# A change to a kernel

A Trainium2 kernel in raw Bass. Each change is traced through the code before it is run; then its result is given, and at the end why.

## The kernel

This version passes the check below. Parts that the changes do not touch are left out, as marked.

~~~python
from contextlib import ExitStack
import numpy as np
import concourse.bass as bass
from concourse import mybir
F32 = mybir.dt.float32
F32R = mybir.dt.float32r
I32 = mybir.dt.int32
ALU = mybir.AluOpType
ACT = mybir.ActivationFunctionType
AX = mybir.AxisListType.X
P = 128
TG = 4
GR = TG * P
HEADS = 8
BLOCKS = P // HEADS
EPS = 1e-5
BIG = 1e30
NODES = 50000
class Step:
    def __init__(self, k, off, turn=2):
        self.k, self.off, self.turn = k, off, turn
    def __add__(self, d):
        return Step(self.k, self.off + d, self.turn)
    def __sub__(self, d):
        return Step(self.k, self.off - d, self.turn)
    @property
    def n(self):
        return self.turn * self.k + self.off
    def before(self, bufs):
        return (self.turn // bufs) * self.k + self.off // bufs
    @property
    def half(self):
        return self.before(2)
    @property
    def par(self):
        return self.off % 2
    def exists(self, count):
        return not isinstance(self.n, int) or 0 <= self.n < count
def chunks(j):
    return [Step(j.k, 2 * j.off + q, 2 * j.turn) for q in range(2)]
def wait_count(eng, sem, count):
    if not (isinstance(count, int) and count <= 0):
        eng.wait_ge(sem, count)
AB = 4
# ... lines 45 to 51 stand in the diff
RO = 4
ENDS_KEPT = 4
SPLITS = 9
NB = 4
TURN_AT = (1, 8)
RSTD_AT = (14, 26, 78)
STATS2_AT = 12
RELU2_AT = 26
def steps(eng, body, first, last, lo, hi, turn=2):
    for s in range(first, lo):
        body(Step(0, s, turn))
    if hi > lo:
        with eng.Fori(lo // turn, hi // turn) as k:
            for s in range(turn):
                body(Step(k, s, turn))
    for s in range(max(lo, hi), last):
        body(Step(0, s, turn))
def build(nc, x, ends_cols, next_cols, type_cols, weight_cols, dst_line, w_src_t, w_dst_t,
          att_src, att_dst, bias, g1, b1, g2, b2, g1_cols, b1_cols, w1_t, ffn_b1_cols, w2_t, ffn_b2, out):
    NROWS, D = x.shape
    NT = NODES // P + 1
    NG = (NT + TG - 1) // TG
    NR = NT * P
    NCH = next_cols.shape[1]
    EP = NCH * P
    BW = EP // BLOCKS
    NPAIR = NCH // 2
    C = D // HEADS
    KC = D // P
    F = w1_t.shape[1]
    MF = F // P
    SC = 2 * HEADS
    WV = D + 2 * SC
    EMPTY = EP
    SQ = 32
# ... lines 87 to 95 stand in the diff
    s_type = nc.dram_tensor("s_type", (EP, 1), I32, kind="Internal").ap()
    s_weight = nc.dram_tensor("s_weight", (EP, 1), I32, kind="Internal").ap()
    h_rows = [nc.dram_tensor(f"h_rows_{i}", (GR, D), F32, kind="Internal").ap() for i in range(2)]
    z_rows = [nc.dram_tensor(f"z_rows_{i}", (GR, D), F32, kind="Internal").ap() for i in range(2)]
    x_tiles = x[0:NR].rearrange("(p t) d -> p t d", p=P)
    out_tiles = out[0:NR].rearrange("(p t) d -> p t d", p=P)
    line_row = line.rearrange("e o -> o e")
    with ExitStack() as ctx:
        def sb(name, shape, dt=F32):
            return ctx.enter_context(nc.sbuf_tensor(name, shape, dt))
        def sem(name):
            return ctx.enter_context(nc.semaphore(name))
# ... lines 108 to 116 left out
        node_rows = sb("node_rows", [P, NT], I32)
# ... lines 118 to 135 left out
        arena = sb("arena", [P, ARENA])
        used = [0]
        def part(dims, dt=None):
            n = int(np.prod(dims))
            a = arena[:, used[0]:used[0] + n]
            used[0] += n
            assert used[0] <= ARENA
            if dt is not None:
                a = a.bitcast(dt)
            if len(dims) == 2:
                a = a.rearrange("p (a b) -> p a b", a=dims[0])
            if len(dims) == 3:
                a = a.rearrange("p (a b c) -> p a b c", a=dims[0], b=dims[1])
            return a
        edge_ends = part([NCH, 2], I32)
        src_i, dst_i = edge_ends[:, :, 0], edge_ends[:, :, 1]
        next_i, type_i = part([NCH], I32), part([NCH], I32)
        ew, type_1, type_0, last = (part([NCH]) for _ in range(4))
        dst_f = part([NCH + 1])
# ... lines 155 to 161 stand in the diff
        chunk_base, place_trash = part([1]), part([1])
        chunk_i, fix_pos = part([2], I32), part([1], I32)
        line_ch = part([P + 2], I32)
        line_f = part([P + 2])
        bounds = part([3, NCH])
        firsts, lasts, befores = (bounds[:, n, :] for n in range(3))
        up, down = part([NCH]), part([NCH])
        starts_here, whole, fin_keep, gin_keep = (part([NCH]) for _ in range(4))
        fin_new, gin_new, fin, gin = (part([NCH]) for _ in range(4))
        in_first, in_last, not_first, not_last = (part([P]) for _ in range(4))
# ... lines 172 to 178 stand in the diff
        base = part([4, D])
        msg_late = arena[:, edges_end:edges_end + (SB - SBN) * 2 * D].rearrange("p (a b) -> p a b", b=D)
        assert edges_end + (SB - SBN) * 2 * D <= used[0]
        both = part([2 * NCH, HEADS])
        alpha, own = both[:, 0:NCH, :], both[:, NCH:2 * NCH, :]
        soft = part([NCH, HEADS])
        records_at = used[0]
        cand, scan_a, scan_b = (part([HEADS, P]) for _ in range(3))
        prob = part([2 * HEADS, P])
        rec_out = arena[:, records_at:records_at + 2 * RO * D].rearrange("p (a b) -> p a b", a=2 * RO)
# ... lines 189 to 195 stand in the diff
        used[0] = edges_end
        w_src, w_dst = part([KC, D]), part([KC, D])
        att = part([4, D])
        att_prod = part([D])
        proj_f = part([KC, 2 * SC])
        used[0] = edges_end
        all_dst, all_num = part([EP], I32), part([BW], I32)
        w1, w2, w_lift = part([KC, F]), part([MF, D]), part([KC, D])
        cmp_a = xb[:, 0, :, :].rearrange("p t d -> p (t d)")[:, 0:BW]
        cmp_b = xb[:, 1, :, :].rearrange("p t d -> p (t d)")[:, 0:BW]
        counts = h[:, 0, 0, 0:2 * BLOCKS]
        number_f = h[:, 0, 1, 0:NCH]
        rank_f = h[:, 0, 2, 0:NCH]
# ... lines 209 to 214 stand in the diff
        y, z = part([TG, D]), part([TG, D])
        res = part([2, TG, D])
        u = part([TG, D])
        ob = part([2, TG, D])
        y_stat, y_mv = part([TG, 6]), part([TG, 2])
# ... lines 220 to 222 left out
        hq, zq = part([NQ, KC * SQ]), part([NQ, KC * SQ])
        h_t, z_t = part([KC, GR]), part([KC, GR])
        def pb(name):
            return ctx.enter_context(nc.psum_tensor(name, [P, 2, 512], F32))
        ps_t, ps_x, ps_f, ps_a = pb("ps_t"), pb("ps_x"), pb("ps_f"), pb("ps_a")
        (weights_in, rows_in, cols_in, consts, setup_step, hidden_in, hidden_pe, hidden_made, proj_hi_ready, weights_split, line_in,
         flag_sum, flag_pe, flag_done, all_in, num_ready, rank_step, ranked, moved_copied, sorted_out, sorted_in, in_order,
# ... lines 230 to 236 stand in the diff
         x_res_ready, res_part, res_ready, f_done, act_hi_ready, act_f_ready, act_lo_ready, act_used,
         h_stored, z_stored, h_quarters, z_quarters, h_turned, z_turned,
         u_ready, u_stats, u_prepared, u_scaled, out_step, out_ready) = (sem(n) for n in """
         weights_in rows_in cols_in consts setup_step hidden_in hidden_pe hidden_made proj_hi_ready weights_split line_in
         flag_sum flag_pe flag_done all_in num_ready rank_step ranked moved_copied sorted_out sorted_in in_order
# ... lines 242 to 248 stand in the diff
         x_res_ready res_part res_ready f_done act_hi_ready act_f_ready act_lo_ready act_used
         h_stored z_stored h_quarters z_quarters h_turned z_turned
         u_ready u_stats u_prepared u_scaled out_step out_ready""".split())
        def sem_pair(name):
            return [sem(f"{name}_{i}") for i in range(2)]
        rec_in, stored = (sem_pair(n) for n in ("rec_in", "stored"))
# ... lines 255 to 261 stand in the diff
            b = f.off % XB
            return xb[:, b, :, :] if b < XK else xb_early[:, b - XK, :, :]
        def wide(a, dims):
            return a.to_broadcast(dims)
        def records_stored(eng):
            for i in range(RO):
                eng.wait_ge(agg_stored[i], 16 * ((NPAIR + RO - 1 - i) // RO))
        def loaded(j):
            b = j.off % SB
            return msg_soon[:, 2 * b:2 * b + 2, :] if b < SBN else msg_late[:, 2 * (b - SBN):2 * (b - SBN) + 2, :]
        def load_ends(eng, c):
            to = 2 * (NPAIR - ENDS_KEPT)
            eng.dma_start(fix_ends[c:to:2, :, :], sums[0:EP].rearrange("(j p c) d -> c j p d", p=P, c=2)[c][0:NPAIR - ENDS_KEPT, 0:P:P - 1, :]).then_inc(fix_in, 16)
        def by_quarter(a):
            return a.rearrange("p (q b f) -> p q b f", q=QS, b=KC)
        def by_half(a):
            return a.rearrange("p (b q f) -> p q b f", q=QS, b=KC)
        def acc(i):
            return ps_a if i.par == 0 else ps_t
        def tiles(g):
            return min(TG, NT - TG * g.n)
        def node_buf(g):
            return (g.off + NPAIR) % NB
        def front_stats(eng, f):
# ... lines 286 to 290 left out
            for t in range(TG):
                eng.bn_aggr(mv[:, f.off % 4, t, :], stat[:, t, :]).then_inc(x_stats, 1)
# ... lines 293 to 315 left out
        def front_relu(eng, f):
            eng.wait_ge(x_scaled, f.n // 2 + 1)
            wait_count(eng, xt_turned, KC * (f.n - 1))
            for t in range(TG):
                eng.activation(h[:, f.par, t, :], gather_buf(f)[:, t, :], ACT.Relu,
                               bias=shift[:, f.off % 4, t:t + 1], scale=rstd[:, f.off % 4, t:t + 1]).then_inc(h_ready, 1)
# ... lines 322 to 334 left out
        def front_lo(eng, f):
            wait_count(eng, xs_done, TG * (f.n - 1))
            for k in range(KC):
                eng.wait_ge(xt_hi, KC * f.n + k + 1)
                eng.tensor_tensor(zt[1][:, f.par, k, :], ps_t[:, k, :], zt[0][:, f.par, k, :].bitcast(F32),
                                  ALU.subtract).then_inc(xt_lo, 1)
        def front_project(eng, f, t, c1):
            if t == 0:
                eng.wait_ge(xt_lo, KC * f.n + KC)
            if t < 2:
                wait_count(eng, xs_out, 2 * (f.n - 1) + 1)
                to = ps_x[:, t, 0:c1]
            else:
                wait_count(eng, msg_made, 2 * (f.n - 2) + t - 1)
                wait_count(eng, xs_out, 2 * (f.n - 1))
                to = (ps_f if f.par == 0 else ps_a)[:, t - 2, 0:c1]
            n = 0
            for k in range(KC):
                for a, b in ((0, 0), (0, 1), (1, 0)):
                    ins = eng.matmul(to, zt[a][:, f.par, k, t * P:(t + 1) * P],
# ... lines 355 to 362 left out
        def _(sp):
# ... lines 364 to 368 left out
            def quarter(q):
                return slice(SQ * q, SQ * q + SQ)
            def rows_of(a, q):
                return a.rearrange("(q b f) n -> q f b n", q=QS, b=KC)[q]
            def cols_of(a, q):
                return a.rearrange("o (q b f) -> q f (b o)", q=QS, b=KC)[q]
            for q in range(QS):
# ... lines 376 to 379 left out
            for q in range(QS):
                sp.dma_start(w_lift[quarter(q)], rows_of(w_src_t, q)).then_inc(rows_in, 16)
                sp.dma_start(g1_col[quarter(q)], cols_of(g1, q), allow_slow_non_contiguous=True).then_inc(rows_in, 16)
            for n, a in enumerate((bias, g1, b1, g2, b2, ffn_b2)):
                sp.dma_start(rows[:, n, :], a.to_broadcast([P, D])).then_inc(rows_in, 16)
            sp.wait_ge(line_in, 16)
            sp.wait_ge(in_order, 1)
            sp.dma_start(line_ch[0:NCH, :], bass.AP(line.tensor, 0, [[P, NCH], [1, P + 2]])).then_inc(line_ch_in, 16)
# ... lines 388 to 395 stand in the diff
                    sp.wait_ge(h_ready, TG * (NPAIR - NB + g.n + 1))
                wait_count(sp, nh_ready, TG * (g.n - NB + 1))
                sp.sem_inc(sp_gate, 1)
                wait_count(sp, x_res_ready, g.n - NB + 1)
                sp.dma_start(xb[:, b, 0:tiles(g), :], x_tiles[:, bass.ds(TG * g.n, tiles(g)), :]).then_inc(x_in[b], 16)
            def pair(j):
# ... lines 402 to 404 left out
                sp.dma_start(msgs.rearrange("(j p c) d -> j p c d", p=P, c=2)[j.n],
                             msg_out[:, j.off % MB, :, :]).then_inc(msg_stored[j.off % MB], 16)
# ... lines 407 to 409 left out
            steps(sp, pair, 0, NPAIR, *PAIR_LOOP)
            def load_pair(j):
                if not j.exists(NPAIR):
                    return
                b = j.off % SB
# ... lines 415 to 420 left out
                wait_count(sp, agg_done, j.n + 1 - SB)
                sp.dma_start(loaded(j), msgs.rearrange("(j p c) d -> j p c d", p=P, c=2)[j.n]).then_inc(msg_loaded[b // 2], 16)
            def sum_pair(j):
# ... lines 424 to 426 left out
                b = 2 * (j.off % RO)
# ... lines 428 to 432 left out
                sp.wait_ge(rec_made, j.n + 1)
                if j.n >= NPAIR - ENDS_KEPT:
                    for c in range(2):
                        sp.dma_start(fix_ends[2 * j.n + c:2 * j.n + c + 1, :, :], rec_out[0:P:P - 1, b + c, :]).then_inc(fix_in, 16)
                sp.dma_start(sums[0:EP].rearrange("(j p c) d -> j p c d", p=P, c=2)[j.n],
                             rec_out[:, b:b + 2, :]).then_inc(agg_stored[j.off % RO], 16)
            steps(sp, sum_pair, 1 - SB, NPAIR, *SUM_LOOP)
            def quarters(n, tile, rows_n, stored_n, landed, turned, to):
# ... lines 441 to 444 left out
                for q in range(QS):
                    sp.dma_start(to[SQ * q:SQ * q + SQ, :, :], rows_n[n % 2].rearrange("(j n) (q e) -> q n j e", n=SQ, q=QS)[q]).then_inc(landed, 16)
            def nodes(i):
# ... lines 448 to 456 left out
                if o.exists(NG):
                    sp.wait_ge(out_ready, o.n + 1)
                    sp.dma_start(out_tiles[:, bass.ds(TG * o.n, tiles(o)), :], ob[:, o.par, 0:tiles(o), :]).then_inc(stored[o.par], 16)
            steps(sp, nodes, -1, NG + 1, *NODE_LOOP)
# ... lines 461 to 464 left out
        def _(pool):
            pool.memset(ident[:, :], 0.0).then_inc(consts, 1)
            pool.memset(ones[:, :], 1.0).then_inc(consts, 1)
            pool.memset(eps[:, :], EPS).then_inc(consts, 1)
            pool.memset(minus_half[:, :], -0.5).then_inc(consts, 1)
            pool.memset(node_rows[:, :], EMPTY).then_inc(empty_set, 1)
            pool.iota(target_i, pattern=[[P, NCH]], base=0, channel_multiplier=1).then_inc(consts, 1)
            pool.iota(place_i.rearrange("p (j c) -> p j c", c=2), pattern=[[2 * P, NPAIR], [1, 2]], base=0, channel_multiplier=2).then_inc(consts, 1)
            pool.iota(chunk_i[:, 0:1], pattern=[[1, 1]], base=0, channel_multiplier=1).then_inc(consts, 1)
# ... lines 474 to 480 stand in the diff
                               pattern=[[1, NCH]], channel_multiplier=-1).then_inc(consts, 1)
            pool.affine_select(out=lower, in_=bounds[:, 1, :], compare_op=ALU.is_gt, fill=0.0, base=0,
                               pattern=[[-1, NCH]], channel_multiplier=1).then_inc(consts, 1)
            pool.wait_ge(flag_done, 1)
            pool.wait_ge(line_in, 16)
            pool.wait_ge(cols_in, 16 * 4)
            disorder = pool.value_load(flag_i[0:1, 0:1], min_val=0, max_val=EP)
            with pool.If(disorder > 0):
                pool.wait_ge(weights_split, 2 * KC)
                pool.dma_start(all_dst, line_row[0:1, 1:EP + 1].to_broadcast([P, EP])).then_inc(all_in, 16)
                pool.iota(all_num, pattern=[[1, BW]], base=0, channel_multiplier=0).then_inc(num_ready, 1)
# ... lines 492 to 494 left out
                with pool.Fori(0, NCH) as c:
                    for n, a in enumerate((rank_i, rank1_i, src_i, dst_i, type_i, ew.bitcast(I32))):
                        pool.tensor_copy(moved[:, n:n + 1], a[:, bass.ds(c, 1)]).then_inc(moved_copied, 1)
                    pool.wait_ge(moved_copied, 6 * c + 6)
                    pool.sem_inc(pool_gate, 1)
                    for to, at, n in ((s_src, 0, 2), (line, 1, 3), (s_type, 0, 4), (s_weight, 0, 5)):
                        pool.indirect_dma_start(to, bass.IndirectOffsetOnAxis(ap=moved[:, at:at + 1], axis=0),
# ... lines 502 to 504 left out
                for to, of in ((src_i, s_src), (dst_i, line[1:EP + 1]), (next_i, line[2:EP + 2]), (type_i, s_type),
                               (ew.bitcast(I32), s_weight)):
                    pool.dma_start(to, of.rearrange("(c p) o -> p (c o)", p=P), allow_slow_non_contiguous=True).then_inc(sorted_in, 16)
                pool.wait_ge(sorted_in, 16 * 5)
            pool.memset(flag_f, 0.0).then_inc(in_order, 1)
            def gather(j):
                if not j.exists(NPAIR):
                    return
                b = j.off % XB
                for t in range(TG):
                    wait_count(pool, h_ready, TG * (j.n - XB) + t + 1)
                    at = edge_ends[:, 2 * j.n + t % 2, 1 - t // 2:2 - t // 2]
                    pool.indirect_dma_start(gather_buf(j)[:, t, :], None, x,
                                            bass.IndirectOffsetOnAxis(ap=at, axis=0)).then_inc(gathered[b], 16)
# ... lines 519 to 528 stand in the diff
                wait_count(pool, nh_ready, TG * (g.n - 1))
                pool.tensor_tensor(n_rstd[:, g.par, :], n_var[:, g.par, :], minus_half[:, 0:TG], ALU.pow).then_inc(n_pow, 1)
                pool.wait_ge(n_pow, g.n + 1)
                pool.tensor_tensor(n_shift[:, g.par, :], n_mm[:, g.par, :], n_rstd[:, g.par, :], ALU.mult).then_inc(n_scaled, 1)
            def pair(j):
                gather(j)
# ... lines 535 to 547 stand in the diff
                pool.sem_inc(pool_gate, 1)
                for t in range(tiles(g)):
                    at = node_rows[:, TG * g.n + t:TG * g.n + t + 1]
                    pool.indirect_dma_start(rec[:, g.par, t, :], None, sums,
                                            bass.IndirectOffsetOnAxis(ap=at, axis=0)).then_inc(rec_in[g.par], 16)
            def first_rstd(n):
# ... lines 554 to 561 left out
            def input_residual(n):
                b = node_buf(n)
                pool.wait_ge(x_in[b], 16 * (n.before(NB) + 1))
                wait_count(pool, out_ready, n.n - NB + 1)
                pool.tensor_tensor(x_res[:, n.off % NB], xb[:, b, :, :], wide(rows[:, 4:5, :], [P, TG, D]), ALU.add).then_inc(x_res_ready, 1)
            def first_residual(n):
                pool.wait_ge(z_ready, n.n + 1)
                wait_count(pool, u_ready, 2 * (n.n - 1))
                if n.n == 0:
                    for t in range(TG):
                        ins = pool.tensor_tensor(by_quarter(res[:, n.par, t, :]), by_half(z[:, t, :]), by_quarter(rows[:, 1, :]), ALU.mult)
# ... lines 573 to 577 left out
            def input_lo(a):
                pool.wait_ge(nt_hi, KC * a.n + KC)
                pool.tensor_tensor(xt[1][:, :, :], h_t, xt[0][:, :, :].bitcast(F32), ALU.subtract).then_inc(nt_lo, KC)
            def z_rest(n):
                pool.wait_ge(zt_hi, KC * n.n + KC)
                pool.tensor_tensor(zt[1][:, n.par, :, :], z_t, zt[0][:, n.par, :, :].bitcast(F32), ALU.subtract).then_inc(zt_lo, KC)
# ... lines 584 to 604 left out
                if n.n > 1 and n.exists(NG):
                    z_rest(n)
            input_residual(Step(0, 0, 4))
            pool.wait_ge(fix_made, 1)
            records_stored(pool)
            pool.wait_ge(empty_stored, 16)
# ... lines 611 to 617 stand in the diff
            steps(pool, nodes, -1, NG + 1, *NODE_LOOP)
        @block.scalar
        def _(act):
            act.dma_start(w_src, w_src_t.rearrange("(k p) n -> p k n", p=P)).then_inc(weights_in, 16)
# ... lines 622 to 628 stand in the diff
            for k in range(KC):
                act.wait_ge(setup_step, 8 * k + 8)
                act.copy(proj[0][:, k, D:WV], proj_f[:, k, :]).then_inc(proj_hi_ready, 1)
            def ffn_hi():
                act.wait_ge(setup_step, 16 + KC + 1 + D // SQ)
                for k in range(KC):
# ... lines 635 to 638 left out
            def pair(j):
# ... lines 640 to 646 left out
                if j.exists(NPAIR):
                    act.wait_ge(xs_done, TG * j.n + 2)
                    wait_count(act, msg_made, 2 * (j.n - 1))
                    act.copy(base[:, 2 * j.par:2 * j.par + 2, :], ps_x[:, :, 0:D])
# ... lines 651 to 655 left out
            steps(act, pair, -4, NPAIR, *PAIR_LOOP)
            def input_relu(a):
# ... lines 658 to 660 left out
                for t in range(TG):
                    to, of = h[:, a.par, t, :], xb[:, node_buf(a), t, :]
                    act.activation(by_half(to) if a.n < 2 else to, by_quarter(of) if a.n < 2 else of, ACT.Relu,
# ... lines 664 to 669 left out
            act.activation(prob[0:NCH], prob[0:NCH], ACT.Exp).then_inc(exp_ready, 1)
            act.activation(unread[:, :], ones[:, :], ACT.Gelu)
            def equals(j):
                act.wait_ge(line_turned, j.n + 1)
                wait_count(act, agg_done, j.n - 1)
                two = slice(2 * j.par, 2 * j.par + 2)
                for q in range(2):
                    act.activation(distance[:, 2 * j.par + q, :], ps_f[:, j.par, q * P:(q + 1) * P], ACT.Abs,
                                   bias=minus_dst[:, 2 * j.n + q:2 * j.n + q + 1], scale=1.0).then_inc(distance_made, 1)
                act.wait_ge(distance_made, 2 * j.n + 2)
                act.activation(eq[:, two, :], distance[:, two, :], ACT.Relu, bias=ones[:, :], scale=-1.0).then_inc(eq_ready, 1)
# ... lines 681 to 695 left out
            def first_norm(n):
# ... lines 697 to 700 left out
                for t in range(TG):
                    to, of = z[:, t, :], y[:, t, :]
                    ins = act.activation(by_half(to) if n.n == 0 else to, by_quarter(of) if n.n == 0 else of, ACT.Identity, bias=y_shift[:, t:t + 1],
# ... lines 704 to 732 left out
            def sum_pair(j):
# ... lines 734 to 736 left out
                if j.n == RELU2_AT:
                    input_relu(Step(0, 2, 4))
            act.wait_ge(masks_made, 1)
            steps(act, sum_pair, 0, NPAIR, *SUM_LOOP)
            steps(act, nodes, -1, NG, *NODE_LOOP)
        @block.vector
        def _(dve):
            def link(ins, s, n):
# ... lines 745 to 752 stand in the diff
            dve.tensor_copy(flag_i[0:1, :], ps_a[0:1, 0, 0:1]).then_inc(flag_done, 1)
            dve.wait_ge(weights_in, 16 * 6)
            n = 0
            for k in range(KC):
                for v in range(4):
                    w = w_src if v < 2 else w_dst
                    link(dve.tensor_tensor(att_prod, w[:, k, :], att[:, v, :], ALU.mult), setup_step, n + 1)
                    link(dve.tensor_reduce(proj_f[:, k, v * HEADS:(v + 1) * HEADS], att_prod.rearrange("p (h c) -> p h c", h=HEADS),
                                           AX, ALU.add), setup_step, n + 2)
                    n += 2
            for c0, c1, of in ((0, D, w_src), (D, WV, proj_f)):
                for k in range(KC):
                    dve.wait_ge(proj_hi_ready, k + 1 if c0 == 0 else KC + k + 1)
                    dve.tensor_tensor(proj[1][:, k, c0:c1], of[:, k, :], proj[0][:, k, c0:c1].bitcast(F32), ALU.subtract).then_inc(weights_split, 1)
            def ffn_scale():
                dve.wait_ge(rows_in, 16 * (7 + 2 * QS))
# ... lines 769 to 771 left out
                for q in range(QS):
                    for k in range(KC):
                        p, c = slice(SQ * q, SQ * q + SQ), SQ * (KC * q + k)
                        dve.tensor_tensor(w_lift[p, k, c:c + SQ], w_lift[p, k, c:c + SQ], ident[p, p], ALU.add).then_inc(setup_step, 1)
            def ffn_lo():
                dve.wait_ge(proj_hi_ready, 4 * KC + 1)
                for k in range(KC):
                    dve.tensor_tensor(lift[1][:, k, :], w_lift[:, k, :], lift[0][:, k, :].bitcast(F32), ALU.subtract).then_inc(weights_split, 1)
                for k in range(KC):
                    dve.tensor_tensor(ffn1[1][:, k, :], w1[:, k, :], ffn1[0][:, k, :].bitcast(F32), ALU.subtract).then_inc(weights_split, 1)
                dve.tensor_tensor(ffn2[1][:, :, :], w2, ffn2[0][:, :, :].bitcast(F32), ALU.subtract).then_inc(weights_split, 1)
            link(dve.tensor_copy(dst_f[:, 1:NCH + 1], dst_i), flag_sum, 4)
            disorder = dve.value_load(flag_i[0:1, 0:1], min_val=0, max_val=EP)
            with dve.If(disorder > 0):
                dve.tensor_copy(number_f, target_i).then_inc(rank_step, 1)
                dve.wait_ge(all_in, 16)
                dve.wait_ge(num_ready, 1)
                with dve.Fori(0, NCH) as c:
                    ops = 3 * BLOCKS + 1
                    mine, num = dst_f[:, bass.ds(c + 1, 1)], number_f[:, bass.ds(c, 1)]
                    for q in range(BLOCKS):
# ... lines 793 to 800 left out
                    dve.wait_ge(rank_step, ops * c + 3 * BLOCKS + 1)
                    dve.tensor_reduce(rank_f[:, bass.ds(c, 1)], counts, AX, ALU.add).then_inc(rank_step, 1)
                dve.wait_ge(rank_step, (3 * BLOCKS + 1) * NCH + 1)
                dve.tensor_copy(rank_i, rank_f).then_inc(ranked, 1)
                dve.tensor_scalar(rank1_i, rank_f, 1.0, None, ALU.add).then_inc(ranked, 1)
            dve.wait_ge(in_order, 1)
            dve.tensor_copy(dst_f[:, 1:NCH + 1], dst_i).then_inc(target_step, 1)
            dve.tensor_copy(type_1, type_i).then_inc(target_step, 1)
            dve.tensor_tensor(last, dst_i, next_i, ALU.not_equal).then_inc(target_step, 1)
# ... lines 810 to 818 stand in the diff
                dve.wait_ge(xs_out, 2 * j.n + 2)
                for q in range(2):
                    dve.scalar_tensor_tensor(out=msg_out[:, j.off % MB, q, :], in0=src[:, q, 0:D], scalar=ew[:, 2 * j.n + q:2 * j.n + q + 1],
                                             in1=base[:, 2 * j.par + q, :], op0=ALU.mult, op1=ALU.subtract).then_inc(msg_made, 1)
            def input_stats(g):
                b = node_buf(g)
                dve.wait_ge(x_in[b], 16 * (g.before(NB) + 1))
# ... lines 826 to 835 left out
            def pair(j):
# ... lines 837 to 840 left out
                if (j + 5).exists(NPAIR):
                    dve.wait_ge(gathered[(j + 5).off % XB], 64 * ((j + 5).before(XB) + 1))
# ... lines 843 to 850 left out
                if j.n == -4:
                    dve.wait_ge(bounds_turned, 1)
                    dve.tensor_copy(bounds, ps_x[:, 0, 0:3 * NCH].rearrange("p (a c) -> p a c", a=3)).then_inc(bounds_step, 1)
                    dve.wait_ge(hidden_in, 16 * (1 + 2 * QS))
# ... lines 855 to 904 left out
            def masks_carried():
# ... lines 906 to 911 left out
                step(dve.memset(fin[0:HEADS, 0:1], -BIG))
                step(dve.memset(gin[0:HEADS, NCH - 1:NCH], -BIG))
                step(dve.tensor_scalar(first_n[C], first_n[C], 2.0, -2.0, ALU.mult, ALU.add))
                step(dve.tensor_scalar(flag_i[C], chunk_i[C, 0:1], 1, None, ALU.bitwise_and))
            def masks_fixed():
                settle()
                step(dve.tensor_scalar(fixed[C], fixed[C], -1.0, 1.0, ALU.mult, ALU.add))
                step(dve.tensor_copy(flag_f[C], flag_i[C]))
# ... lines 920 to 922 left out
                step(dve.scalar_tensor_tensor(out=first_n[C], in0=flag_f[C], scalar=float(1 - P), in1=first_n[C], op0=ALU.mult, op1=ALU.add))
                settle()
                step(dve.tensor_tensor(first_n[C], first_n[C], place_trash[C], ALU.subtract))
# ... lines 926 to 929 left out
            t0, t1 = (wide(a.rearrange("p (c o) -> p c o", o=1), [P, NCH, HEADS]) for a in (type_0, type_1))
            def scores(c0, c1):
                at = slice(c0, c1)
                dve.wait_ge(xs_out, c1)
                step(dve.tensor_tensor(alpha[:, at], src_sc[:, at, 0:HEADS], dst_sc[:, at, SC:SC + HEADS], ALU.add))
                step(dve.tensor_tensor(soft[:, at], src_sc[:, at, HEADS:SC], dst_sc[:, at, SC + HEADS:2 * SC], ALU.add))
                step(dve.tensor_tensor(own[:, at], dst_sc[:, at, 0:HEADS], dst_sc[:, at, SC:SC + HEADS], ALU.add))
# ... lines 937 to 946 left out
            score_ends = {to - (to == NPAIR): (2 * of, 2 * to) for of, to in zip([0] + stops, stops)}
            steps(dve, pair, -5, NPAIR, *PAIR_LOOP)
# ... lines 949 to 957 left out
            def scan(to, mask, of, first, op0, op1, turn=1):
                for hd in range(HEADS):
                    dve.tensor_tensor_scan(to[C, hd, ::turn], mask[C, ::turn], of[C, hd, ::turn], first, op0, op1).then_inc(scan_step, 1)
                ticks[0] += HEADS
# ... lines 962 to 970 left out
            dve.tensor_tensor(gin_new[0:HEADS, 0:NCH - 1], ps_f[0:HEADS, 0, 1:NCH], starts_here[0:HEADS, 1:NCH], ALU.add).then_inc(scan_step, 1)
            dve.tensor_tensor(fin_new[0:HEADS, 1:NCH], ps_f[0:HEADS, 0, P:P + NCH - 1], starts_here[0:HEADS, 1:NCH], ALU.add).then_inc(scan_step, 1)
            ticks[0] += 2
            dve.wait_ge(scan_step, ticks[0])
            dve.tensor_tensor_scan(fin[0:HEADS, 1:NCH], fin_keep[0:HEADS, 1:NCH], fin_new[0:HEADS, 1:NCH], -BIG, ALU.add, ALU.max).then_inc(carry_ready, 1)
            flip = lambda a: a[0:HEADS, 0:NCH - 1][:, ::-1]
            dve.tensor_tensor_scan(flip(gin), flip(gin_keep), flip(gin_new), -BIG, ALU.add, ALU.max).then_inc(carry_ready, 1)
            dve.wait_ge(carry_turned, 1)
            tick(dve.tensor_copy(edge_max[C], ps_f[C, 1, 0:2 * HEADS].rearrange("p (a h) -> p a h", a=2)))
            for n, a in enumerate((not_first, not_last)):
                for hd in range(HEADS):
                    dve.scalar_tensor_tensor(out=scan_b[C, hd, :], in0=a[C], scalar=edge_max[C, n, hd:hd + 1], in1=scan_b[C, hd, :],
                                             op0=ALU.add, op1=ALU.max).then_inc(scan_step, 1)
                ticks[0] += HEADS
                dve.wait_ge(scan_step, ticks[0])
            dve.tensor_tensor(edge_p[C], turned(ps_t), scan_b[C], ALU.subtract).then_inc(diff_ready, 1)
            dve.tensor_tensor(own_p[C], turned(ps_x), scan_b[C], ALU.subtract).then_inc(diff_ready, 1)
# ... lines 988 to 993 left out
            tick(dve.tensor_copy(edge_sum[C], ps_f[C, 0, 0:2 * HEADS].rearrange("p (a h) -> p a h", a=2)))
            for n, a in enumerate((in_first, in_last)):
                for hd in range(HEADS):
                    dve.scalar_tensor_tensor(out=own_p[C, hd, :], in0=a[C], scalar=edge_sum[C, n, hd:hd + 1], in1=own_p[C, hd, :],
                                             op0=ALU.mult, op1=ALU.add).then_inc(scan_step, 1)
                ticks[0] += HEADS
# ... lines 1000 to 1007 left out
            def weigh(j):
                b = j.off % SB
                dve.wait_ge(msg_loaded[b // 2], 32 * j.before(SB) + (32 if (j - j.n % 2 + 1).exists(NPAIR) else 16))
                m = loaded(j).rearrange("p c (h d) -> p c h d", h=HEADS)
                dve.tensor_tensor(m, m, alpha[:, 2 * j.n:2 * j.n + 2, :].rearrange("p c (h o) -> p c h o", o=1).to_broadcast([P, 2, HEADS, D // HEADS]),
                                  ALU.mult).then_inc(vals_ready, 1)
            def record(j):
                dve.wait_ge(agg_done, j.n + 1)
                wait_count(dve, agg_stored[j.off % RO], 16 * j.before(RO))
                dve.tensor_tensor(rec_out[:, 2 * (j.off % RO):2 * (j.off % RO) + 2, :], ps_a[:, j.par, :].rearrange("p (c d) -> p c d", c=2),
                                  wide(rows[:, 0:1, :], [P, 2, D]), ALU.add).then_inc(rec_made, 1)
# ... lines 1019 to 1047 left out
            def turn(n, landed, of, to, turned):
                dve.wait_ge(landed, 64 * (n + 1))
                dve.transpose(to.rearrange("p k n -> p (k n)"), of.rearrange("p j (k f) -> p k j f", k=KC)).then_inc(turned, 1)
# ... lines 1051 to 1056 left out
            def input_lo(a):
                for k in range(KC):
                    dve.wait_ge(nt_hi, KC * a.n + k + 1)
                    dve.tensor_tensor(xt[1][:, k, :], ps_t[:, k, :], xt[0][:, k, :].bitcast(F32), ALU.subtract).then_inc(nt_lo, 1)
            def z_rest(n):
                for k in range(KC):
                    dve.wait_ge(zt_hi, KC * n.n + k + 1)
                    dve.tensor_tensor(zt[1][:, n.par, k, :], ps_t[:, k, :], zt[0][:, n.par, k, :].bitcast(F32),
                                      ALU.subtract).then_inc(zt_lo, 1)
# ... lines 1066 to 1083 left out
            def centre(o):
                for t in range(TG):
                    dve.scalar_tensor_tensor(out=u[:, t, :], in0=u[:, t, :], scalar=u_mv[:, t, 0:1], in1=rows[:, 3, :],
                                             op0=ALU.subtract, op1=ALU.mult).then_inc(out_step, 1)
            def finish(o):
# ... lines 1089 to 1092 left out
                for t in range(TG):
                    ins = dve.scalar_tensor_tensor(out=ob[:, o.par, t, :], in0=u[:, t, :], scalar=u_rstd[:, t:t + 1],
                                                   in1=x_res[:, o.off % NB, t, :], op0=ALU.mult, op1=ALU.add)
                ins.then_inc(out_ready, 1)
            def act_rest(i, m):
# ... lines 1098 to 1100 left out
                dve.tensor_tensor(act_lo[:, m % AB, :], ps_f[:, m % 2, :], act_hi[:, m % AB, :].bitcast(F32),
                                  ALU.subtract).then_inc(act_lo_ready, 1)
            def nodes(i):
# ... lines 1104 to 1136 left out
                if back:
                    finish(o)
                if on:
                    act_rest(i, 6)
                if on and front:
                    lift_add(a)
# ... lines 1143 to 1151 stand in the diff
            dve.tensor_tensor(fix_rec[C], ps_a[C, 0, 0:D], fix_ends[C, 0, :], ALU.add).then_inc(fix_made, 1)
# ... lines 1153 to 1159 stand in the diff
            for m in range(MF):
                for k in range(KC):
                    ins = pe.matmul(ps_a[:, 1, m:m + 1], w1[:, k, m * P:(m + 1) * P], b1_col[:, k:k + 1],
                                    start=(k == 0), stop=(k == KC - 1))
            ins.then_inc(hidden_pe, 1)
# ... lines 1165 to 1178 left out
            steps(pe, pair, -1, NPAIR, *PAIR_LOOP)
            pe.wait_ge(alpha_ready, 1)
            pe.wait_ge(xt_lo, KC * NPAIR)
            for of, to in ((alpha, ps_t), (own, ps_x)):
                for hd in range(HEADS):
                    ins = pe.transpose(to[0:NCH, hd // 4, (hd % 4) * P:(hd % 4 + 1) * P], of[:, :, hd], ident[:, :])
# ... lines 1185 to 1187 left out
            pe.transpose(ps_f[0:HEADS, 0, 0:NCH], scan_b[0:NCH, :, 0], ident[0:NCH, 0:NCH])
            pe.transpose(ps_f[0:HEADS, 0, P:P + NCH], scan_b[0:NCH, :, P - 1], ident[0:NCH, 0:NCH]).then_inc(ends_turned, 1)
            pe.wait_ge(carry_ready, 2)
            pe.transpose(ps_f[0:NCH, 1, 0:HEADS], fin[0:HEADS, :], ident[0:HEADS, 0:HEADS])
            pe.transpose(ps_f[0:NCH, 1, HEADS:2 * HEADS], gin[0:HEADS, :], ident[0:HEADS, 0:HEADS]).then_inc(carry_turned, 1)
            pe.wait_ge(sums_ready, 1)
            pe.matmul(ps_f[0:NCH, 0, 0:HEADS], up[0:NCH, :], scan_b[0:NCH, :, P - 1], start=True, stop=True, skip_group_check=True)
            pe.matmul(ps_f[0:NCH, 0, HEADS:2 * HEADS], down[0:NCH, :], scan_b[0:NCH, :, 0], start=True, stop=True, skip_group_check=True).then_inc(sums_carried, 1)
# ... lines 1196 to 1200 left out
            def line(j):
                wait_count(pe, distance_made, 2 * (j.n - 1))
                for q in range(2):
                    at = 2 * j.n + q + 1
                    ins = pe.transpose(ps_f[:, j.par, q * P:(q + 1) * P], dst_f[:, at:at + 1].to_broadcast([P, P]), ident[:, :])
                ins.then_inc(line_turned, 1)
            def sum_pair(j):
                if (j + 1).exists(NPAIR):
                    line(j + 1)
                if j.exists(NPAIR):
                    pe.wait_ge(eq_ready, j.n + 1)
                    pe.wait_ge(vals_ready, j.n + 1)
                    wait_count(pe, rec_made, j.n - 1)
# ... lines 1214 to 1216 left out
                    ins.then_inc(agg_done, 1)
# ... lines 1218 to 1234 left out
            def ffn2_piece(i, m):
# ... lines 1236 to 1238 left out
                for t in range(tiles(i)):
# ... lines 1240 to 1242 left out
                    to = acc(i)[:, t // 2, (t % 2) * D:(t % 2 + 1) * D]
                    pe.matmul(to, act_hi[:, m % AB, cols], ffn2[0][:, m, :], start=(m == 0 and t % 2 == 0), stop=False, skip_group_check=True)
                    pe.matmul(to, act_hi[:, m % AB, cols], ffn2[1][:, m, :], start=False, stop=False, skip_group_check=True)
                    ins = pe.matmul(to, act_lo[:, m % AB, cols], ffn2[0][:, m, :], start=False, stop=(m == MF - 1), skip_group_check=True)
# ... lines 1247 to 1254 left out
            def lift_tile(a, t):
# ... lines 1256 to 1261 left out
                to = ps_x[:, t // 2, (t % 2) * D:(t % 2 + 1) * D]
                j = 0
                for k in range(KC):
                    for b, c in ((0, 0), (0, 1), (1, 0)):
                        ins = pe.matmul(to, xt[b][:, k, t * P:(t + 1) * P], lift[c][:, k, :],
# ... lines 1267 to 1295 left out
            steps(pe, sum_pair, -1, NPAIR, *SUM_LOOP)
            pe.wait_ge(fix_step, 1)
            pe.wait_ge(rec_made, NPAIR)
            pe.matmul(ps_a[0:NCH, 0, 0:D], up[0:NCH, :], fix_ends[0:NCH, 1, :], start=True, stop=True).then_inc(fix_pe, 1)
            steps(pe, nodes, -1, NG + 1, *NODE_LOOP)
def kernel(x, src, dst, edge_type_2, edge_weight, L0_gnn_W_src, L0_gnn_W_dst, L0_gnn_att_src, L0_gnn_att_dst,
# ... lines 1302 to 1318 left out
    put = {
        "x": np.concatenate([a["x"], np.zeros((rows - n, d), a["x"].dtype)]),
        "ends_cols": np.stack([columns(padded(a["src"], n)), columns(dst_p)], axis=-1).reshape(P, -1),
# ... lines 1322 to 1342 left out
    args = {k: nc.dram_tensor(f"in_{k}", v.shape, mybir.dt.from_np(v.dtype), kind="ExternalInput").ap()
            for k, v in put.items()}
    out = nc.dram_tensor("out_0", (rows, d), F32, kind="ExternalOutput").ap()
# ... lines 1346 to 1348 left out
~~~

## The check

Each version is built for the chip and then run in the instruction-level simulator with its race detector on. The run must end, and the outputs must be finite and agree with the reference within bounds. A version can fail by a data race, a semaphore race, a deadlock, NaN or inf, wrong values, a read of memory that it has not written, or a refusal by the build. The simulator fills memory that was never written with NaN and refuses most reads of bytes that still belong to an earlier tile.

## Change 1, to the kernel above

~~~diff
--- before.py
+++ after.py
@@ -45,7 +45,7 @@
 LAG = 2
 XB = 8
 XK = 4
-RB = 4
+DUMPS = 7
 MB = 4
 SB = 20
 SBN = 6
@@ -87,9 +87,9 @@
     QS = P // SQ
     NQ = GR // SQ
     assert NB == XK and (XB - XK) * TG * D == 2 * AB * GR and (NPAIR - NB) % XB > XK and NPAIR % XB == 1
-    assert D == KC * P and NODES < NR <= NROWS and NCH % 2 == 0 and NCH < P and EP % BLOCKS == 0 and NPAIR > RELU2_AT and NCH > RSTD_AT[2] and D == 2 * P and QS * KC * SQ == D
+    assert NCH % DUMPS == 0 and D == KC * P and NODES < NR <= NROWS and NCH % 2 == 0 and NCH < P and EP % BLOCKS == 0 and NPAIR > RELU2_AT and NCH > RSTD_AT[2] and D == 2 * P and QS * KC * SQ == D
     sums = nc.dram_tensor("sums", (EP + P, D), F32, kind="Internal").ap()
-    row_of = [nc.dram_tensor(f"row_of_{i}", (NROWS + P, 1), I32, kind="Internal").ap() for i in range(RB)]
+    row_of = nc.dram_tensor("row_of", (NROWS + DUMPS * P, 1), I32, kind="Internal").ap()
     msgs = nc.dram_tensor("msgs", (EP, D), F32, kind="Internal").ap()
     line = nc.dram_tensor("line", (EP + 2, 1), I32, kind="Internal").ap()
     s_src = nc.dram_tensor("s_src", (EP, 1), I32, kind="Internal").ap()
@@ -155,7 +155,8 @@
         target_f = part([NCH])
         records = part([NCH, 2], I32)
         target_i, place_i = records[:, :, 0], records[:, :, 1]
-        trash, flag_f = part([1]), part([1])
+        part([1])
+        flag_f = part([1])
         flag_i = part([1], I32)
         g1_col, b1_col = part([KC]), part([KC])
         upper, lower = part([NCH]), part([NCH])
@@ -172,7 +173,7 @@
         reset_f, reset_b, keep_f, keep_b = (part([P]) for _ in range(4))
         first_n, goes_on, spans, fixed = (part([1]) for _ in range(4))
         edge_max, edge_sum = part([2, HEADS]), part([2, HEADS])
-        minus_dst = part([NCH])
+        minus_dst, dump_f = part([NCH]), part([NCH])
         edges_end = used[0]
         src_sc, dst_sc = part([NCH, SC]), part([NCH, 2 * SC])
         msg_out = part([MB, 2, D])
@@ -189,7 +190,6 @@
         assert 2 * RO * D <= 2 * HEADS * P
         fix_ends = prob[:, 0:4, :].rearrange("p (a h) e -> p a (h e)", a=2)
         fix_rec = prob[:, 4:6, :].rearrange("p h e -> p (h e)")
-        other_rows = prob[:, 6:2 * HEADS, :].rearrange("p h e -> p (h e)")[:, 0:(RB - 1) * NT].bitcast(I32).rearrange("p (b t) -> p b t", b=RB - 1)
         edge_p, own_p = prob[:, 0:HEADS, :], prob[:, HEADS:2 * HEADS, :]
         distance, eq = part([4, P]), part([4, P])
         msg_soon = part([2 * SBN, D])
@@ -209,6 +209,7 @@
         rank_i = h[:, 0, 3, 0:NCH].bitcast(I32)
         rank1_i = h[:, 1, 3, 0:NCH].bitcast(I32)
         moved = h[:, 1, 2, 0:6].bitcast(I32)
+        dump_i = h[:, 1, 0, 0:NCH].bitcast(I32)
         used[0] = 0
         rec = part([2, TG * D]).rearrange("p b (t d) -> p b t d", t=TG)
         x_res = part([NB, TG * D]).rearrange("p b (t d) -> p b t d", t=TG)
@@ -230,7 +231,7 @@
          cols_ready, rows_cleared, empty_set, empty_stored, stat_step, x_stats, x_root, x_pow, x_rstd, x_scaled,
          h_ready, xt_turned, xt_hi, xt_lo, xs_done, xs_out, msg_made, alpha_ready, alpha_turned, alpha_copied, line_ch_in, bounds_step, bounds_turned, mask_step, masks_made,
          scan_step, ends_ready, ends_turned, carry_ready, carry_turned, diff_ready, exp_ready, sums_ready, sums_carried, coef_ready, coef_turned, coef_out,
-         vals_ready, line_turned, distance_made, eq_ready, agg_done, rec_made, fix_in, fix_step, fix_pe, fix_made, fix_stored, target_ready, target_step, node_rows_set,
+         vals_ready, line_turned, distance_made, eq_ready, agg_done, rec_made, fix_in, fix_step, fix_pe, fix_made, fix_stored, target_ready, target_step,
          sp_gate, pool_gate, dve_gate, node_rows_in,
          n_stats, n_prepared, n_pow, n_scaled, nh_ready, nt_turned, nt_hi, nt_lo, lifted,
          y_made, y_stats, y_prepared, y_pow, y_scaled, z_ready, zt_turned, zt_hi, zt_lo,
@@ -242,7 +243,7 @@
          cols_ready rows_cleared empty_set empty_stored stat_step x_stats x_root x_pow x_rstd x_scaled
          h_ready xt_turned xt_hi xt_lo xs_done xs_out msg_made alpha_ready alpha_turned alpha_copied line_ch_in bounds_step bounds_turned mask_step masks_made
          scan_step ends_ready ends_turned carry_ready carry_turned diff_ready exp_ready sums_ready sums_carried coef_ready coef_turned coef_out
-         vals_ready line_turned distance_made eq_ready agg_done rec_made fix_in fix_step fix_pe fix_made fix_stored target_ready target_step node_rows_set
+         vals_ready line_turned distance_made eq_ready agg_done rec_made fix_in fix_step fix_pe fix_made fix_stored target_ready target_step
          sp_gate pool_gate dve_gate node_rows_in
          n_stats n_prepared n_pow n_scaled nh_ready nt_turned nt_hi nt_lo lifted
          y_made y_stats y_prepared y_pow y_scaled z_ready zt_turned zt_hi zt_lo
@@ -255,7 +256,7 @@
         msg_stored = [sem(f"msg_stored_{i}") for i in range(MB)]
         agg_stored = [sem(f"agg_stored_{i}") for i in range(RO)]
         x_in = [sem(f"x_in_{i}") for i in range(NB)]
-        rows_stored = [sem(f"rows_stored_{i}") for i in range(RB)]
+        rows_stored = [sem(f"rows_stored_{i}") for i in range(DUMPS)]
         gathered = [sem(f"gathered_{i}") for i in range(XB)]
         msg_loaded = [sem(f"msg_loaded_{i}") for i in range(SB // 2)]
         def gather_buf(f):
@@ -388,8 +389,7 @@
             sp.wait_ge(empty_set, 1)
             sp.wait_ge(rows_in, 16 * (7 + 2 * QS))
             sp.dma_start(sums[EMPTY:EMPTY + P, :], rows[:, 0, :]).then_inc(empty_stored, 16)
-            for i in range(RB):
-                sp.dma_start(row_of[i][0:NR, :].rearrange("(p t) o -> p (t o)", p=P), node_rows[:, :]).then_inc(rows_cleared, 16)
+            sp.dma_start(row_of[0:NR, :].rearrange("(p t) o -> p (t o)", p=P), node_rows[:, :]).then_inc(rows_cleared, 16)
             def load_nodes(g):
                 b = node_buf(g)
                 if g.n < NB:
@@ -474,7 +474,8 @@
             pool.iota(chunk_i[:, 1:2], pattern=[[1, 1]], base=EP + 1, channel_multiplier=1).then_inc(consts, 1)
             pool.memset(bounds, 1.0).then_inc(consts, 1)
             pool.iota(flag_i, pattern=[[1, 1]], base=NROWS, channel_multiplier=1).then_inc(consts, 1)
-            pool.wait_ge(consts, 10)
+            pool.iota(dump_i.rearrange("p (a b) -> p a b", b=DUMPS), pattern=[[0, NCH // DUMPS], [P, DUMPS]], base=NROWS, channel_multiplier=1).then_inc(consts, 1)
+            pool.wait_ge(consts, 11)
             pool.affine_select(out=ident[:, :], in_=ident[:, :], compare_op=ALU.not_equal, fill=1.0, base=0,
                                pattern=[[-1, P]], channel_multiplier=1).then_inc(consts, 1)
             pool.affine_select(out=upper, in_=bounds[:, 0, :], compare_op=ALU.is_gt, fill=0.0, base=0,
@@ -519,10 +520,10 @@
             def place(c):
                 if c.n in RSTD_AT:
                     input_rstd(Step(0, RSTD_AT.index(c.n), 4))
-                b = c.off % RB
-                wait_count(pool, rows_stored[b], 16 * c.before(RB))
+                b = c.n % DUMPS
+                wait_count(pool, rows_stored[b], 16 * (c.n // DUMPS))
                 pool.sem_inc(pool_gate, 1)
-                pool.indirect_dma_start(row_of[b], bass.IndirectOffsetOnAxis(ap=records[:, c.n, 0:1], axis=0),
+                pool.indirect_dma_start(row_of, bass.IndirectOffsetOnAxis(ap=records[:, c.n, 0:1], axis=0),
                                         records[:, c.n, 1:2], None).then_inc(rows_stored[b], 16)
             def input_rstd(g):
                 pool.wait_ge(n_prepared, 2 * g.n + 2)
@@ -535,13 +536,11 @@
             pool.wait_ge(in_order, 1)
             steps(pool, pair, 0, NPAIR, *PAIR_LOOP)
             pool.wait_ge(target_ready, 1)
-            pool.wait_ge(rows_cleared, 16 * RB)
-            steps(pool, place, 0, NCH, NCH, NCH, RB)
-            for i in range(RB):
-                pool.wait_ge(rows_stored[i], 16 * ((NCH + RB - 1 - i) // RB))
-            pool.wait_ge(rec_made, 1)
-            for to, of in zip([node_rows[:, :]] + [other_rows[:, i, :] for i in range(RB - 1)], row_of):
-                pool.dma_start(to, of[0:NR, :].rearrange("(p t) o -> p (t o)", p=P)).then_inc(node_rows_in, 16)
+            pool.wait_ge(rows_cleared, 16)
+            steps(pool, place, 0, NCH, NCH, NCH)
+            for i in range(DUMPS):
+                pool.wait_ge(rows_stored[i], 16 * (NCH // DUMPS))
+            pool.dma_start(node_rows[:, :], row_of[0:NR, :].rearrange("(p t) o -> p (t o)", p=P)).then_inc(node_rows_in, 16)
             def gather_records(g):
                 wait_count(pool, rec_in[g.par], 64 * g.half)
                 wait_count(pool, y_made, 2 * (g.n - 1))
@@ -611,7 +610,7 @@
             pool.wait_ge(masks_made, 1)
             pool.indirect_dma_start(sums, bass.IndirectOffsetOnAxis(ap=fix_pos[0:NCH, :], axis=0), fix_rec[0:NCH, :], None).then_inc(fix_stored, 16)
             input_residual(Step(0, 1, 4))
-            pool.wait_ge(node_rows_set, RB - 1)
+            pool.wait_ge(node_rows_in, 16)
             pool.wait_ge(fix_stored, 16)
             for g in range(2):
                 gather_records(Step(0, g, 4))
@@ -622,7 +621,7 @@
             act.dma_start(w_dst, w_dst_t.rearrange("(k p) n -> p k n", p=P)).then_inc(weights_in, 16)
             for n, a in enumerate((att_src[0:1], att_src[1:2], att_dst[0:1], att_dst[1:2])):
                 act.dma_start(att[:, n, :], a.to_broadcast([P, D])).then_inc(weights_in, 16)
-            act.wait_ge(consts, 13)
+            act.wait_ge(consts, 14)
             act.wait_ge(weights_in, 16 * 6)
             for k in range(KC):
                 act.copy(proj[0][:, k, 0:D], w_src[:, k, :]).then_inc(proj_hi_ready, 1)
@@ -745,8 +744,8 @@
                 ins.then_inc(s, 1)
                 dve.wait_ge(s, n)
             dve.wait_ge(cols_in, 16 * 4)
-            dve.wait_ge(consts, 13)
-            link(dve.tensor_copy(trash, flag_i), flag_sum, 1)
+            dve.wait_ge(consts, 14)
+            link(dve.tensor_copy(dump_f, dump_i), flag_sum, 1)
             link(dve.tensor_tensor(target_f, dst_i, next_i, ALU.is_gt), flag_sum, 2)
             dve.tensor_reduce(flag_f, target_f, AX, ALU.add).then_inc(flag_sum, 1)
             dve.wait_ge(flag_pe, 1)
@@ -810,9 +809,9 @@
             dve.wait_ge(target_step, 3)
             dve.tensor_scalar(type_0, type_1, -1.0, 1.0, ALU.mult, ALU.add).then_inc(cols_ready, 1)
             link(dve.tensor_scalar(minus_dst, dst_f[:, 1:NCH + 1], -1.0, None, ALU.mult), target_step, 4)
-            link(dve.tensor_scalar(target_f, dst_f[:, 1:NCH + 1], trash, None, ALU.subtract), target_step, 5)
+            link(dve.tensor_tensor(target_f, dst_f[:, 1:NCH + 1], dump_f, ALU.subtract), target_step, 5)
             link(dve.tensor_tensor(target_f, target_f, last, ALU.mult), target_step, 6)
-            dve.tensor_scalar(target_i, target_f, trash, None, ALU.add).then_inc(target_ready, 1)
+            dve.tensor_tensor(target_i, target_f, dump_f, ALU.add).then_inc(target_ready, 1)
             def message(j):
                 src = ps_f if j.par == 0 else ps_a
                 wait_count(dve, msg_stored[j.off % MB], 16 * j.before(MB))
@@ -1143,9 +1142,6 @@
                 if on:
                     act_rest(i, 7)
             steps(dve, sum_pair, 0, NPAIR + 1, *SUM_LOOP)
-            dve.wait_ge(node_rows_in, 16 * RB)
-            for i in range(RB - 1):
-                link(dve.tensor_tensor(node_rows[:, :], node_rows[:, :], other_rows[:, i, :], ALU.min), node_rows_set, i + 1)
             dve.wait_ge(fix_in, 16 * (2 + 2 * ENDS_KEPT))
             dve.tensor_tensor(fix_ends[C, 1, :], fix_ends[C, 1, :], rows[C, 0, :], ALU.subtract).then_inc(fix_step, 1)
             dve.wait_ge(fix_pe, 1)
@@ -1153,7 +1149,7 @@
             steps(dve, nodes, -1, NG + 1, *NODE_LOOP)
         @block.tensor
         def _(pe):
-            pe.wait_ge(consts, 13)
+            pe.wait_ge(consts, 14)
             pe.wait_ge(flag_sum, 3)
             pe.matmul(ps_a[0:1, 0, 0:1], flag_f, ones[:, :], start=True, stop=True).then_inc(flag_pe, 1)
             pe.wait_ge(hidden_in, 16 * (1 + 2 * QS))
~~~

### Trace

1. Hunks in order.
- Constants: `RB = 4` goes, `DUMPS = 7` comes.
- Assert `NCH % DUMPS == 0`; `row_of` becomes one DRAM tensor of `NROWS + DUMPS * P` rows.
- `trash` becomes an unnamed `part([1])`.
- `dump_f = part([NCH])` is added to the arena; `other_rows` is dropped from `prob`.
- `dump_i` is a view of `h[:, 1, 0, 0:NCH]`.
- Semaphore `node_rows_set` goes from both lists; `rows_stored` has 7 entries.
- SP clears one tensor, so `rows_cleared` ends at 16.
- Pool adds an iota; `consts` waits go 10 to 11 and 13 to 14.
- `place` cycles over 7 semaphores on one tensor.
- Pool drops `rec_made` and loads `node_rows` once; later it waits `node_rows_in` 16.
- ACT, DVE and PE wait `consts` 14.
- DVE computes targets with `dump_f`, and loses the min merge.

2. Shape. `NPAIR % XB == 1`, `NCH < P` and `NCH > RSTD_AT[2]` (78) leave NPAIR 41, 49 or 57, so NCH is 82, 98 or 114. Only 98 divides by 7. The input size is not printed, but 98 = 14 x 7 and a deliberate 7 fit together. NCH = 98, NPAIR = 49, EP = 12544 are used below.

3. Do the `consts` counts agree? Memsets of ident, ones, eps, minus_half give 4. Iotas of target_i, place_i and two of chunk_i give 8, bounds 9, flag_i 10, dump_i 11. `node_rows` counts on `empty_set`. Three affine selects make 14. The printed ACT, DVE and PE waiters move to 14.

4. The new iota: pattern `[[0, 14], [P, 7]]`, base NROWS, multiplier 1, on a `p a b` view with b = 7. Element (p, c) = NROWS + 128*(c % 7) + p, at most NROWS + 895, and `row_of` has NROWS + 896 rows. In bounds. GpSimd writes SBUF only, which is legal.

5. Who else touches `h[:, 1, 0, 0:98]`? `counts`, `number_f` and `rank_f` are in h[:, 0]; `moved` and `rank1_i` are in h[:, 1, 2] and h[:, 1, 3]. DVE reads `dump_i` after `consts` 14, and `link` waits for that copy. The first relu writes h only after gathers, which follow `in_order`, which follows pool's `flag_done` wait, which DVE raises later than the copy. Overwriting is ordered.

6. `dump_f` lifetime. It sits before `edges_end`, so the weight and attention layouts do not overlay it. It is at about words 4077 to 4174, inside `x_res` slots 1 and 2, written only after `fix_made`. Its last reader raises `target_ready`, which pool awaits first. Safe.

7. Does the arena still fit? Edges end moves from 4077 to 4175. Adding src_sc 1568, dst_sc 3136, msg_out 2048, base 1024, both 1568, soft 784, scans 3072, prob 2048, distance and eq 1024, msg_soon 3072 gives 23519 words. The sorting layout, if F is 1024, ends near 22111. `ARENA` is defined in left-out lines, so `used[0] <= ARENA` cannot be tested; the growth is 392 bytes. The `msg_late` assert is relative to `edges_end` (7168 against 7776) and holds.

8. Target values. `(dst - dump) * last + dump` in fp32: all are integers far below 2^24, so it is exact. last = 1 gives dst, last = 0 gives NROWS + 128*(c % 7) + p. Each step is linked through `target_step` 4, 5, 6. `target_f` and `dump_f` are both [P, 98]; the int32 output goes through a stride of 2, as before.

9. Do concurrent scatters collide? `steps(pool, place, 0, NCH, NCH, NCH)` unrolls 0 to 97 with plain integers. c = 0..6: counts 0, no wait, semaphores 0 to 6, dump blocks 0 to 6. c = 7: semaphore 0, waits 16, block 0 again, after c = 0 landed. c = 50: semaphore 1, waits 112. c = 97: semaphore 6, waits 208. Each ends at 224 = 16*14, the final wait. The Trainium skill's DMA page says two DMAs through the same engine are not ordered, so up to seven scatters are open together. Their dump blocks are distinct, and in one scatter the dumps differ by p. Real targets come from edges with `last` set; destinations are sorted before this point, so each destination occurs once. No byte is written twice unordered. Whether a detector works by actual rows or by whole tensors is not stated; by actual rows nothing overlaps.

10. Clearing and reading back. SP stores `node_rows` into rows 0..NR, and pool waits `rows_cleared` 16 before the first scatter. The final load follows all seven semaphores and reads 0..NR only, so uninitialised dump rows are never read. Its write to `node_rows` follows the SP read through `rows_cleared`. `gather_records` runs after `node_rows_in` 16. Rows without edges keep EMPTY, so the min merge is not needed.

11. What did pool's `rec_made` wait protect besides `other_rows`? Next comes `input_residual(Step(0, 0, 4))`, before `fix_made`. It writes x_res slot 0, words 2048 to 3071. Those hold the tail of `down`, `starts_here`, the keeps, `fin`, `gin`, `in_first` and part of `in_last`, read by DVE and PE in the softmax. Its own waits are `x_in[1]`, loaded once `h_ready` passes, and out_ready with no count. Neither shows the softmax over, so the removal looks dangerous.

12. Is another wait left? `place(78)` calls `input_rstd(Step(0, 2, 4))`, which waits `n_prepared` 6, the third group's statistics. `STATS2_AT = 12` with `RELU2_AT = 26`, the latter seen in ACT's `sum_pair`, points to DVE preparing group 2 at pair 12 of its sum loop, after the softmax. The exact lines (1019 to 1047) are left out. On that placement place(78) orders pool after every DVE scan and after `sums_carried`, which came from PE's reads of `down`. The removed wait was then redundant.

13. Removed DVE waits. `node_rows_in` and the min chain fed only `node_rows_set`. `fix_ends` and `fix_rec` still wait on `fix_in` and `fix_pe`. `records` bytes become `rec` slot 0 only by pool's gathers, after pool awaited all scatters. No cycle arises: pool's chain loses a wait and gains none on DVE.

14. Weighing. No certain fault is found. The riskiest new access is the seven open scatters into one `row_of`, closed by the distinct dump blocks and `wait_count(pool, rows_stored[b], 16 * (c.n // DUMPS))`. The next is `x_res` slot 0, closed by `n_prepared` at place(78). What remains is a detector coarser than rows, the unseen `ARENA`, and the unseen placement of the statistics. The forecast is a pass.

Verdict before the run: it passes the check (chance of passing: 77 in 100).

### Result

The version passed the check. It also gave the right result on a Trainium2 chip.

## Why change 1 passed

A near version failed with a data race:

~~~text
RaceCondition: Single-core race (core 0)
READ(arena) without proper synchronization with prior op WRITE(arena) which is Pool instruction #323, but this READ is only synchronized with Pool instructions through #301.
Prior Instruction I-4086 :  PL TensorTensor wait:S[x_in_1]>=16 out=[dt.float32@arena_set+2048:[[23552, 128], [1, 1024]]] in=[dt.float32@xb_set+1024:[[4096, 128], [1, 1024]], dt.float32@rows_set+1024:[[1536, 128], [0, 4], [1, 256]]] op=AluOpType.add  update:S[x_res_ready]++1
[cut]
~~~

From that version to this one:

~~~diff
--- before.py
+++ after.py
@@ -156,6 +156,6 @@
         records = part([NCH, 2], I32)
         target_i, place_i = records[:, :, 0], records[:, :, 1]
+        part([1])
         flag_f = part([1])
-        dump_f = part([NCH])
         flag_i = part([1], I32)
         g1_col, b1_col = part([KC]), part([KC])
@@ -174,5 +174,5 @@
         first_n, goes_on, spans, fixed = (part([1]) for _ in range(4))
         edge_max, edge_sum = part([2, HEADS]), part([2, HEADS])
-        minus_dst = part([NCH])
+        minus_dst, dump_f = part([NCH]), part([NCH])
         edges_end = used[0]
         src_sc, dst_sc = part([NCH, SC]), part([NCH, 2 * SC])
~~~

The weak point is arena packing. `x_res` follows `rec` (2 x 1024 words), so its slot 0 is words 2048 to 3071. Pool fills it with `input_residual(Step(0, 0, 4))`, which stands before `pool.wait_ge(fix_made, 1)`. PE still reads `up` late, in `pe.matmul(ps_a[0:NCH, 0, 0:D], up[0:NCH, :], ...)`, after `rec_made` reaches NPAIR.

With NCH = 98, the only count the asserts allow, `up` occupies words 1939 to 2036, 11 words clear of slot 0. The unnamed `part([1])` in the place of `trash`, together with `dump_f` placed after `minus_dst`, keeps it there.

The near version put the 98-word `dump_f` ahead of `flag_i` without that one-word filler. The parts from `flag_i` through `minus_dst` sat 97 words higher, and `up` became 2036 to 2133. The message names the Pool add that writes 1024 words at `arena_set+2048` after `x_in_1`. The printed part does not name the reader; PE's `up` matmul is likely, since `up` is the only part pushed from wholly below 2048 into the slot.

The rule, from the message, is that a read needs synchronization with the prior write to the same bytes. The passing version has no such overlap. The chip also gave the right result.

The trace in hindsight. The forecast was right, but only part of the reason was found. Steps 11 and 12 looked at the right write, slot 0, yet passed over `up`, which ends just below it and is read after place(78); `n_prepared` would not protect that read.

False: step 13, "`records` bytes become `rec` slot 0". `records` is words 981 to 1176, so it lies in slots 0 and 1; both are filled by Pool's gathers after the scatters, so the conclusion stands.

Step 7 left `ARENA` open. The message prints a row of 23552 words, so its 23519 fits with 33 to spare. The pass settles the scatter doubt of step 9 for this detector. Step 12 rested on left-out lines; the pass fits its placement but does not show it.

To carry over. When a buffer is added to a hand-packed arena that is reused from word 0, recompute the offsets of every part behind it, and check which late-read parts now cross into a slot that another engine fills early.
